# A change to a kernel

A Trainium2 kernel in raw Bass for eight cores. Each change is traced through the code before it is run; then its result is given, and at the end why.

## The inputs

From the reference program:

~~~python
kernel_name = 'mk_adaln_d1_jaxref_1024_30a9f1'
~~~

The reference program's inputs, by name, type and shape, before any split over the cores:

~~~text
L0_attn_x: float32 [8, 4096, 1024]
L0_attn_ln1_w: float32 [1024]
L0_attn_ln1_b: float32 [1024]
L0_attn_q_w: float32 [1024, 1024]
L0_attn_q_b: float32 [1024]
L0_attn_k_w: float32 [1024, 1024]
L0_attn_k_b: float32 [1024]
L0_attn_v_w: float32 [1024, 1024]
L0_attn_v_b: float32 [1024]
L0_attn_o_w: float32 [1024, 1024]
L0_attn_o_b: float32 [1024]
L0_attn_ln2_w: float32 [1024]
L0_attn_ln2_b: float32 [1024]
L0_attn_fc_w: float32 [4096, 1024]
L0_attn_fc_b: float32 [4096]
L0_attn_proj_w: float32 [1024, 4096]
L0_attn_proj_b: float32 [1024]
L0_ffn_w_gate: float32 [4096, 1024]
L0_ffn_w_up: float32 [4096, 1024]
L0_ffn_w_down: float32 [1024, 4096]
L0_c: float32 [8, 1024]
L0_wmod: float32 [1024, 6144]
~~~

## The kernel

This version passes the check below. Parts that the changes do not touch are left out, as marked.

~~~python
import numpy as np
import ml_dtypes
from contextlib import ExitStack
import concourse.bass as bass
import concourse.mybir as mybir
from concourse.bass_utils import run_bass_kernel_spmd
F32 = mybir.dt.float32
BF16 = mybir.dt.bfloat16
F16 = mybir.dt.float16
FP8 = mybir.dt.float8e4
I32 = mybir.dt.int32
I8 = mybir.dt.int8
# ... lines 13 to 18 left out
KC = D // 128
EPS = 1e-5
TTOT = 4096
CX = 256
def build_nc(ttot=TTOT):
    NX = ttot // CX
    NP = NX
    NT = ttot // 128
    nc = bass.Bass("TRN2", target_bir_lowering=False)
    dr = {}
    def din(name, shape, dt=F32):
        dr[name] = nc.dram_tensor(name, list(shape), dt, kind="ExternalInput").ap()
# ... lines 31 to 43 left out
    out = nc.dram_tensor("out", [ttot, D], F32, kind="ExternalOutput").ap()
    def dscr(name, shape, dt):
        return nc.dram_tensor(name, list(shape), dt, kind="Internal").ap()
# ... lines 47 to 59 left out
    def at(name, kib, shape, dt=F32, extra=0):
        return nc.alloc_sbuf_tensor_at(name, list(shape), dt,
                                       offset=BASE + int(kib * 1024) + extra)
    def sem(name):
        return ctx.enter_context(nc.semaphore(name))
# ... lines 65 to 108 left out
    prep = [at("prep%d" % i, 160 + 2 * i, [128, 512]) for i in range(3)]
# ... lines 110 to 145 left out
    def sm(name, shape, dt=F32):
        n = int(np.prod(shape[1:])) * (4 if dt in (F32, I32) else 2)
        n = (n + 31) // 32 * 32
        t = nc.alloc_sbuf_tensor_at(name, list(shape), dt, offset=BASE + small[0])
# ... lines 150 to 173 left out
    rw = sm("rw", [128, 3])
# ... lines 175 to 186 left out
    TR = P[3][:, :].bitcast(BF16)
    XB = [P[0], P[1], P[2]]
    SA, SB, NUM, DEN = P[4], P[5], P[6], P[7]
# ... lines 190 to 192 left out
    UB = [P[1], P[2]]
# ... lines 194 to 220 left out
    ptr_mm = sem("ptr_mm"); pev_out = sem("pev_out")
    fc_mm = sem("fc_mm"); gelu_out = sem("gelu_out")
    pj_mm = sem("pj_mm"); pj_t = sem("pj_t"); pj_g = sem("pj_g"); pj_out = sem("pj_out")
    xp_in = [sem("xp_in%d" % j) for j in range(2)]
    x1_st = [sem("x1_st%d" % j) for j in range(2)]
# ... lines 226 to 232 stand in the diff
    fb_in = sem("fb_in")
    w_in = [sem("w_in%d" % j) for j in range(4)]
    dq_in = sem("dq_in");
    pt_st = [sem("pt_st%d" % b) for b in range(2)]
    a_in = [sem("a_in%d" % b) for b in range(2)]
# ... lines 238 to 241 left out
    s_s = sem("s_s")
# ... lines 243 to 263 left out
    for c in range(NX):
        for sl, kind in enumerate(slots(c)):
            n = slot_number(c, sl)
            if kind == "kq":
                xadd(("kq", c, n), kq_act, 16 * c + 2 * n + 2)
            elif kind == "v":
# ... lines 270 to 296 left out
    FCORD = list(range(16)) + list(range(24, 32)) + list(range(16, 24))
    PJPART = (0, 2, 3, 1)
    def hbt(c, j):
        return hb[(c % 4) * 2 + j]
    def x2_stored(c, j):
        return x2_st[2 * (c % 2) + j], 16 * (c // 2 + 1)
    bg = [[] for _ in range(NP)]
    stats = [("stat", w, b) for w in range(3) for b in range(64)]
# ... lines 305 to 318 stand in the diff
    def share(steps, chunks, room):
        done = 0
        for k, c in enumerate(chunks):
            upto = len(steps) * sum(room[:k + 1]) // sum(room)
            bg[c].extend(steps[done:upto])
            done = upto
    share(stats, list(range(CS + 1)), [5] + [10] * CS)
    tch = list(range(CS + 1, CT + 1))
    share(tern, tch, [6 if c in MODC else 10 for c in tch])
    bgflat = [st for c in range(NP) for st in bg[c]]
# ... lines 329 to 331 left out
    nterns = {}
    tcount = 0
    for q, st in enumerate(bgflat):
        if st[0] == "tern":
            nterns[q] = tcount
            tcount += 1
    def tern_slot(n):
        return n % 4 if n < NFIRST else n % 8
# ... lines 340 to 347 left out
    for n in range(192):
        w, b = tern[n][1:]
        sl = tern_slot(n)
        free = []
        if sl in last_in:
            w0, b0 = tern[last_in[sl]][1:]
            if w0 or g_group(b0)[1] != 1:
                free.append((w8_st[sl], 16 * stored[sl]))
            if w0 == 0:
                free.append((t_sum, 4 * g_group(b0)[0] + 4))
# ... lines 358 to 365 left out
    for q, st in enumerate(bgflat):
# ... lines 367 to 373 left out
    def bg_src(s):
        kind, w, b = s
        if kind == "mod":
# ... lines 377 to 382 left out
    def bg_parts(c):
        lo, hi = bgbase[c], bgbase[c + 1]
        n = hi - lo
        if c == 0:
            cut = [0, 0, 0]
        elif c in MODC:
            cut = [0, 4, 16]
        else:
            cut = [0, n // 4, n // 2]
        rest = n - cut[2]
        cut += [cut[2] + rest // 4, cut[2] + rest // 2, cut[2] + 3 * rest // 4, n]
        return [range(lo + cut[i], lo + cut[i + 1]) for i in range(6)]
# ... lines 395 to 403 left out
    with nc.Block() as block:
        @block.sync
        def _(s):
# ... lines 407 to 545 left out
            def bg_store(q):
                kind, w, b = bgflat[q]
                if kind == "tern":
                    sl = tern_slot(nterns[q])
# ... lines 550 to 561 left out
            def g_store(q):
                kind, w, b = bgflat[q]
                if kind == "tern" and w == 0 and g_group(b)[1] == 3:
                    m = g_group(b)[0]
                    s.wait_ge(t_sum, 4 * m + 4)
                    for x in range(4):
                        s.dma_start(out=scr_g7[m % 4, :, GT1 + x, m // 4, :], in_=tt[x][:]
                                    ).then_inc(tt_st, 16)
            def bg_loads(qs):
                for q in qs:
                    if q >= 3:
                        s.wait_ge(prep_used, q - 2)
                    s.dma_start(out=prep[q % 3][:], in_=bg_src(bgflat[q])
                                ).then_inc(prep_in[q % 3], 16)
# ... lines 576 to 579 left out
            def x1_load(i):
                s.wait_ge(x1_st[i % 2], 16 * (i // 2 + 1))
                if i < 4:
                    last = (2 * NP - 2) % 4
                    s.wait_ge(pj_out, 4 * NP if i in (last, last + 1) else 4 * (NP - 1))
                else:
                    s.wait_ge(f_xq, i - 3)
                s.dma_start(out=x1r[i % 4][:], in_=scr_x1[128 * i:128 * (i + 1), :]
                            ).then_inc(x2_in[i % 4], 16)
# ... lines 589 to 595 left out
            def a_load(i, x):
                tile = 2 * i + x // 2
                s.wait_ge(pt_st[x % 2], 16 * (tile + 1))
                if i == 0:
                    s.wait_ge(f_u, 8 * NT - 12 + 4 * (x // 2))
                elif i == 1:
# ... lines 602 to 607 stand in the diff
                parts = bg_parts(c)
                if c > 0 and c + 1 < NP:
                    x2_load(2 * (c + 1))
                    x2_load(2 * (c + 1) + 1)
                for j in range(2):
                    if c > 0:
                        s.wait_ge(x1_st[j], 16 * c)
                    else:
                        s.wait_ge(*x2_stored(NX - 1, j))
                    s.dma_start(out=xp[j][:], in_=xtile(2 * c + j)).then_inc(xp_in[j], 16)
# ... lines 618 to 623 stand in the diff
                        g_store(q)
                    s.wait_ge(row_st, 64)
                    for sl in range(8):
                        s.wait_ge(w8_st[sl], 16 * stored[sl])
                    s.wait_ge(tt_st, 64 * 16)
# ... lines 629 to 636 stand in the diff
                            s.dma_start(out=Uw[:, 2 * j + h, :, :], in_=scr_u8[j + 4 * h]
                                        ).then_inc(w_in[j], 16)
                    s.wait_ge(fc_mm, 32 * NP)
                    for j in range(2):
                        s.dma_start(out=G7[:, j], in_=scr_g7[j]).then_inc(w_in[j], 16)
                for pi in range(2, 6):
                    bg_loads(parts[pi])
                    for m in range(2):
                        if c == MODC[m] + 1 and pi == 5:
                            s.wait_ge(mod_fix, 17 + m)
                            s.dma_start(out=scr_mod[m:m + 1, :], in_=acc[0:1, :]
                                        ).then_inc(row_st, 16)
                    if pi % 2 == 1:
                        j = (pi - 2) // 2
                        i = 2 * c + j
# ... lines 652 to 657 stand in the diff
            def pt_store(tile, half):
                s.wait_ge(f_pT, 4 * tile + 2 * half + 2)
                s.dma_start(out=scr_p[tile, half], in_=pT[half][:]).then_inc(pt_st[half], 16)
            def dq_load(m):
                if m > 0:
                    s.wait_ge(t_sum, 64 + 4 * m)
                s.dma_start(out=dq[:], in_=scr_dq[:, m]).then_inc(dq_in, 16)
            def dt_store(m):
                s.wait_ge(t_sum, 64 + 4 * m + 4)
                s.dma_start(out=scr_dt[:, m], in_=dt[:]).then_inc(tt_st, 16)
            def d_load(g, group):
                if g == 0:
                    s.wait_ge(tt_st, TT0 + 16 * 16)
                s.wait_ge(g_p, 7 * (group + 1))
                for dst, src in (((DB11, scr_dq[:, :, 0, :]),),
                                 ((DT2, scr_dt[:, :, 1, :]), (DB21, scr_dq[:, :, 2, :])),
# ... lines 674 to 681 stand in the diff
                sums = DM0 <= i < DM0 + 8
                m = 2 * (i - DM0)
                if last:
                    for j in range(4):
                        x1_again(j)
# ... lines 687 to 705 left out
                if more:
                    x1_load(2 * i + 4)
# ... lines 708 to 711 left out
                if more:
                    x1_load(2 * i + 5)
# ... lines 714 to 727 left out
            for i in range(NT // 2):
                more = i + 2 < NT // 2
                if more:
# ... lines 731 to 733 left out
                if more:
# ... lines 735 to 737 left out
                if more:
# ... lines 739 to 741 left out
                if more:
# ... lines 743 to 746 left out
        def _(g):
# ... lines 748 to 830 left out
            def y_mod(t):
# ... lines 832 to 835 left out
                g.tensor_tensor(out=xs[:], in0=xs[:], in1=cb1[:], op=ALU.mult).then_inc(y_h, 1)
# ... lines 837 to 849 left out
            def d_sums(m):
                g.wait_ge(dq_in, 16 * (m + 1))
                if m > 0:
                    g.wait_ge(tt_st, TT0 + 16 * m)
                b11, b12, b21, b22 = (dq[:, y, :] for y in range(4))
                t1, t2, t3, t4 = (dt[:, x, :] for x in range(4))
                g.tensor_tensor(out=t1, in0=b12, in1=b11, op=ALU.subtract, saturate=False
                                ).then_inc(t_sum, 1)
                g.tensor_tensor(out=t3, in0=b22, in1=b12, op=ALU.subtract, saturate=False
                                ).then_inc(t_sum, 1)
                g.wait_ge(t_sum, 64 + 4 * m + 1)
                g.tensor_tensor(out=t2, in0=b22, in1=t1, op=ALU.subtract, saturate=False
                                ).then_inc(t_sum, 1)
                g.wait_ge(t_sum, 64 + 4 * m + 3)
                g.tensor_tensor(out=t4, in0=b21, in1=t2, op=ALU.subtract, saturate=False
                                ).then_inc(t_sum, 1)
# ... lines 866 to 884 left out
        def _(t):
            t.wait_ge(silu_done, 1)
            mb = [P[0], P[1], P[2], P[4]]
            for kc in range(KC):
                t.wait_ge(wm_in[kc % 3], 16 * (kc // 3 + 1))
                for n in range(4):
                    mm = t.matmul(out=mb[n][:], lhsT=siluc[:, kc:kc + 1].broadcast_to((128, 128)),
                                  rhs=wm[kc % 3][:, 512 * n:512 * (n + 1)],
                                  start=(kc == 0), stop=(kc == KC - 1))
                mm.then_inc(wm_used, 1)
            def tr_half(src, r):
                for kc in range(4 * r, 4 * r + 4):
                    o = (kc % 4) * CX
                    for j in range(2):
                        mm = t.transpose(out=TR[:, o + 128 * j:o + 128 * j + 128],
                                         in_=src[j][:, 128 * kc:128 * (kc + 1)],
                                         identity=ident[:])
                return mm
# ... lines 903 to 916 left out
            def xbank(kind, c, i):
                u = xidx[(kind, c, i)]
# ... lines 919 to 922 left out
            def attn_S(a):
# ... lines 924 to 929 left out
                for gi in range(4):
                    g = 4 * st + gi
                    for th, bank, done in ((0, SA, at_SA), (1, SB, at_SB)):
                        mm = t.matmul(out=bank[:, 128 * gi:128 * (gi + 1)],
# ... lines 934 to 936 left out
                        if gi == 3:
                            mm.then_inc(done, 1)
            def attn_ND(a):
# ... lines 940 to 953 left out
                for gi in range(4):
                    for th, smx in ((0, s0), (1, s1)):
                        mm = t.matmul(out=NUM[64 * th:64 * th + 64, 128 * gi:128 * (gi + 1)],
                                      lhsT=Vg[:, 16 * th + 4 * st + gi, :],
                                      rhs=smx[:, 128 * gi:128 * (gi + 1)], start=True, stop=True)
                mm.then_inc(at_nd, 1)
# ... lines 960 to 964 left out
            def o_use(c, n):
# ... lines 966 to 969 left out
                for kc in range(KC):
                    mm = t.matmul(out=bank[:], lhsT=amid[c % 2][:, kc, 128 * j:128 * (j + 1)],
                                  rhs=Wo[:, kc, 512 * hf:512 * (hf + 1)],
                                  start=(kc == 0), stop=(kc == KC - 1))
                mm.then_inc(o_mm, 1)
            def fc_use(c, u, bank):
                xt = xn2T[c % 2]
                for b in range(2):
                    oc = FCORD[2 * u + b]
# ... lines 979 to 986 left out
                    for kc in range(KC):
                        mm = t.matmul(out=bank[:, CX * b:CX * b + CX],
                                      lhsT=Wt[:, kc, f0:f0 + 128], rhs=xt[:, kc, :],
                                      start=(kc == 0), stop=(kc == KC - 1))
                    mm.then_inc(fc_mm, 1)
            for c in range(NX):
# ... lines 993 to 996 left out
                for sl, kind in enumerate(slots(c)):
# ... lines 998 to 1004 left out
                    if kind == "kq":
# ... lines 1006 to 1011 left out
                        for b in range(2):
                            fb = 2 * (n % 4) + b
                            for kc in range(KC):
                                if sl == 0 and b == 0 and kc == 4:
                                    t.wait_ge(ev_out, 8 * c + 8)
                                mm = t.matmul(out=bank[:, CX * b:CX * b + CX],
# ... lines 1018 to 1020 left out
                            mm.then_inc(kq_mm, 1)
                    elif kind == "v":
# ... lines 1023 to 1026 left out
                        for kc in range(KC):
                            mm = t.matmul(out=bank[:], lhsT=xt[:, kc, 128 * j:128 * (j + 1)],
                                          rhs=Wv[:, kc, 512 * hf:512 * (hf + 1)],
                                          start=(kc == 0), stop=(kc == KC - 1))
                        mm.then_inc(v_mm, 1)
# ... lines 1032 to 1058 left out
            def tr_pairs(bank, w0, src, q):
                words = src[:, 1024 * q:1024 * (q + 1)].bitcast(BF16)
# ... lines 1061 to 1071 left out
            def pbank(kind, c, i):
                w = pidx[(kind, c, i)]
# ... lines 1074 to 1076 left out
            def pj_mms(c, u, bank, kcs, first, last):
                j, n = u // 2, u % 2
                for kc in kcs:
                    mm = t.matmul(out=bank[:], lhsT=hid[:, (kc + 16) % 32, 128 * j:128 * (j + 1)],
                                  rhs=PJ[:, kc, 512 * n:512 * (n + 1)],
                                  start=(kc == first), stop=(kc == last))
                return mm
            t.wait_ge(gelu_out, 32)
            for k, r in enumerate(PJPART):
# ... lines 1086 to 1089 left out
                for u in range(4):
                    if k == 0:
                        t.wait_ge(*p0free[u])
                    mm = pj_mms(0, u, P0B[u], range(8 * r, 8 * r + 8), 0, 15)
                    if k == 3:
                        mm.then_inc(pj_mm, 1)
                        if u in (0, 2):
                            tr_p(1, u // 2)
            for c in range(1, NP):
                t.wait_ge(pev_out, 8 * c + 8)
                for u in range(16):
                    fc_use(c, u, pbank("f", c, u))
                    if c == CS + 1 and u == 9:
                        t.wait_ge(sum_step, 1)
                        t.matmul(out=P[7][:, 0:3], lhsT=onecol[:].broadcast_to((128, 128)),
                                 rhs=ptot[:], start=True, stop=True).then_inc(sum_mm, 1)
                for u in range(4):
# ... lines 1107 to 1113 left out
                                     rhs=acc[:, 256 * u:256 * u + 512], start=True, stop=True
                                     ).then_inc(mod_mm, 1)
                    bank = pbank("p", c, u)
                    if u == 0:
                        for q in range(8):
                            t.wait_ge(gelu_out, 32 * c + 4 * q + 4)
# ... lines 1120 to 1129 stand in the diff
                    if u < 2 and c + 1 < NP:
                        tr_p(c + 1, u)
            def tr_act(tile, half):
                hh = 2 * tile + half
                i, y = tile // 2, tile % 2
                t.wait_ge(f_pq, 8 * i + max(PQ[y, 2 * half], PQ[y, 2 * half + 1]))
                if i == NT // 2 - 1:
                    bank = LASTB[2 * y + half]
                    if 2 * y + half == 1:
                        t.wait_ge(pev_out, 8 * NP + NT)
                    elif y == 1:
                        t.wait_ge(f_p, 8 * NT)
                else:
                    bank = P[7]
                if hh == 0:
                    t.wait_ge(mod_ev, 8)
                else:
                    t.wait_ge(f_pT, 2 * hh)
                tr_pairs(bank, 0, pqb[y], 2 * half)
                tr_pairs(bank, 512, pqb[y], 2 * half + 1).then_inc(f_tp, 1)
            def g_product(bank, lhs, j, x, first=True):
                for r in range(4):
                    mm = t.matmul(out=bank[:], lhsT=lhs[:, r, :], rhs=G7[:, j, x, r, :],
                                  start=(first and r == 0), stop=(r == 3),
                                  skip_group_check=not first)
                mm.then_inc(g_p, 1)
            X, V, Z, W = WB[0]
            for i in range(NT // 2):
# ... lines 1158 to 1160 left out
                more = i + 1 < NT // 2
                for j in range(4):
# ... lines 1163 to 1170 left out
                    if i > 0 and j == 1:
                        tr_act(2 * i - 2, 0)
                    elif i > 0 and j == 3:
                        tr_act(2 * i - 1, 1)
                    if j == 0:
                        t.wait_ge(s_s, 4 * i + 2)
# ... lines 1177 to 1184 left out
                    if j == 0:
                        t.wait_ge(s_s, 4 * i + 3)
# ... lines 1187 to 1192 left out
                    g_product(X, A12, j, GB21, first=False)
                    if j == 0:
                        t.wait_ge(s_s, 4 * i + 4)
# ... lines 1196 to 1199 left out
                    if i > 0 and j == 2:
                        tr_act(2 * i - 1, 0)
                    for y in range(4):
# ... lines 1203 to 1207 left out
                        for kc in range(KC):
                            mm = t.matmul(out=UB[l % 2][:], lhsT=(XA, XB2)[y // 2][:, kc, :],
                                          rhs=Uw[:, 2 * j + y % 2, kc, :],
                                          start=(kc == 0), stop=(kc == KC - 1))
                        mm.then_inc(f_u, 1)
                        if more and j == 3 and y == 0:
                            tr_xq(2 * i + 2)
                            tr_xq(2 * i + 3)
                        if i > 0 and j == 1 and y == 1:
                            tr_act(2 * i - 2, 1)
            def product(bank, lhs, rhs, first=True):
                for m in range(16):
                    mm = t.matmul(out=bank[:], lhsT=lhs[:, m, :], rhs=rhs[:, m, :],
                                  start=(first and m == 0), stop=(m == 15),
                                  skip_group_check=not first)
                mm.then_inc(g_p, 1)
            for i in range(NT // 2):
# ... lines 1225 to 1237 left out
                product(X, A11, DB11)
                t.wait_ge(s_s, 2 * NT + 4 * i + 3)
                if i == 0:
                    t.wait_ge(w_in[1], 48 + 32)
                    t.wait_ge(f_c, 4 * NG - 1)
# ... lines 1243 to 1253 stand in the diff
                    t.wait_ge(f_c, 4 * NG + 3 * (i - 2) + 1)
                product(W, S1, DT1)
                if i == 0:
                    t.wait_ge(f_c, 4 * NG)
                    tr_act(NT - 2, 1)
                elif i >= 2:
                    t.wait_ge(f_c, 4 * NG + 3 * (i - 2) + 3)
# ... lines 1261 to 1272 stand in the diff
        def _(v):
            v.memset(ones64[:], 1.0)
            v.memset(onecol[:], 1.0)
            v.memset(epsc[:], EPS)
            v.memset(halfc[:], -0.5).then_inc(init_done, 1)
# ... lines 1278 to 1291 left out
            def ln_center(i):
# ... lines 1293 to 1296 left out
                v.scalar_tensor_tensor(out=hbt(c, j)[:], in0=xr[j][:], scalar=mv[j][:, 0:1],
                                       in1=g1[:], op0=ALU.subtract, op1=ALU.mult
                                       ).then_inc(ln_t, 1)
            def ln_scale(i):
# ... lines 1301 to 1303 left out
                v.scalar_tensor_tensor(out=hbt(c, j)[:], in0=hbt(c, j)[:], scalar=rs[j][:],
                                       in1=sa[:], op0=ALU.mult, op1=ALU.add).then_inc(ln_h, 1)
# ... lines 1306 to 1317 left out
            def ln_nbias(i):
# ... lines 1319 to 1322 left out
                v.scalar_tensor_tensor(out=nb[j][:], in0=mv2[j][:, 0:1], scalar=-1.0,
                                       in1=rs2[j][:], op0=ALU.mult, op1=ALU.mult
# ... lines 1325 to 1348 left out
            def p_nbias(i):
# ... lines 1350 to 1355 left out
                v.scalar_tensor_tensor(out=nb[j][:], in0=mv[j][:, 0:1], scalar=-1.0,
                                       in1=rs[j][:], op0=ALU.mult, op1=ALU.mult
# ... lines 1358 to 1410 left out
            def masks(a):
# ... lines 1412 to 1414 left out
                v.tensor_tensor(out=Sm[0][:], in0=SA[:], in1=mask[:], op=ALU.mult
                                ).then_inc(at_mask, 1)
                v.wait_ge(at_SB, a + 1)
                v.tensor_tensor(out=Sm[1][:], in0=SB[:], in1=mask[:], op=ALU.mult
                                ).then_inc(at_mask, 1)
            def quotient(a):
# ... lines 1421 to 1430 left out
                v.tensor_tensor(
# ... lines 1432 to 1435 left out
                    op=ALU.mult).then_inc(at_num, 1)
# ... lines 1437 to 1444 left out
            def ga_step(q):
# ... lines 1446 to 1448 left out
                if q % 16 < 2:
                    v.tensor_scalar(out=dst, in0=gring[q % 4][:], scalar1=siluc[:, 0:1],
                                    scalar2=None, op0=ALU.mult).then_inc(gx_step, 1)
                else:
                    v.wait_ge(gx_step, q - 1)
                    v.scalar_tensor_tensor(out=dst, in0=gring[q % 4][:],
                                           scalar=siluc[:, kc:kc + 1], in1=dst, op0=ALU.mult,
                                           op1=ALU.add).then_inc(gx_step, 1)
            def signed(dst, f0):
                for hf in range(2):
                    hs = slice(512 * hf, 512 * (hf + 1))
                    v.scalar_tensor_tensor(out=gsc[0][:], in0=dst[:, hs], scalar=-1.0,
                                           in1=dst[:, hs], op0=ALU.mult, op1=ALU.max
                                           ).then_inc(mod_fix, 1)
                    v.tensor_scalar(out=gsc[1][:], in0=dst[:, hs], scalar1=0.0, scalar2=2.0,
                                    op0=ALU.is_ge, op1=ALU.mult).then_inc(mod_fix, 1)
# ... lines 1465 to 1468 left out
                    v.scalar_tensor_tensor(out=dst[:, hs], in0=gsc[1][:], scalar=-1.0,
                                           in1=gsc[0][:], op0=ALU.add, op1=ALU.mult
# ... lines 1471 to 1581 left out
            def g_sums(m, q):
# ... lines 1583 to 1585 left out
                if m > 0:
                    v.wait_ge(tt_st, 64 * m)
                v.tensor_tensor(out=t1[:], in0=b12[:], in1=b11[:], op=ALU.subtract, saturate=False
                                ).then_inc(t_sum, 1)
                v.tensor_tensor(out=t3[:], in0=b22[:], in1=b12[:], op=ALU.subtract, saturate=False
                                ).then_inc(t_sum, 1)
                v.wait_ge(t_sum, 4 * m + 1)
                v.tensor_tensor(out=t2[:], in0=b22[:], in1=t1[:], op=ALU.subtract, saturate=False
                                ).then_inc(t_sum, 1)
                v.wait_ge(t_sum, 4 * m + 3)
                v.tensor_tensor(out=t4[:], in0=b21[:], in1=t2[:], op=ALU.subtract, saturate=False
                                ).then_inc(t_sum, 1)
            def bg_step(q):
                kind, w, b = bgflat[q]
                v.wait_ge(prep_in[q % 3], 16 * (q // 3 + 1))
                src = prep[q % 3]
                if kind == "mod":
# ... lines 1603 to 1605 left out
                    if b < 2:
# ... lines 1607 to 1609 left out
                        v.tensor_scalar(out=dst, in0=src[:], scalar1=siluc[:, 0:1], scalar2=None,
                                        op0=ALU.mult).then_inc(acc_step, 1)
                    else:
                        v.wait_ge(acc_step, k - 1)
                        v.scalar_tensor_tensor(out=dst, in0=src[:], scalar=siluc[:, kc:kc + 1],
                                               in1=dst, op0=ALU.mult, op1=ALU.add
                                               ).then_inc(acc_step, 1)
                    v.wait_ge(acc_step, k + 1)
                    v.sem_inc(prep_used, 1)
                elif kind == "stat":
                    v.tensor_reduce(out=psums[:, 64 * w + b:64 * w + b + 1], in_=src[:], axis=AX,
                                    op=ALU.add, apply_absolute_value=True).then_inc(prep_used, 1)
# ... lines 1622 to 1630 stand in the diff
                        v.wait_ge(row_st, 64)
                    v.tensor_scalar(out=pf8[tern_slot(n)][:], in0=si, scalar1=1.0, scalar2=-1.0,
                                    op0=ALU.min, op1=ALU.max, saturate=False
                                    ).then_inc(prep_used, 1)
                    if w == 0 and g_group(b)[1] == 3:
                        g_sums(g_group(b)[0], q)
# ... lines 1637 to 1642 left out
            def pj_evac(c, u):
# ... lines 1644 to 1655 left out
                v.tensor_tensor(out=xs, in0=xs, in1=gat[:, hs], op=ALU.mult).then_inc(pj_g, 1)
# ... lines 1657 to 1668 left out
            def y_stats(tl):
                y = tl % 2
                xs = x1r[tl % 4]
                v.wait_ge(x2_in[tl % 4], 8 * NP + 16 * (tl // 4 + 1))
                if tl >= 2:
                    v.wait_ge(ln_ag, LN0 + tl - 1)
                v.bn_stats(out=yst[y][:, 0, :], in_=xs[:, 0:512])
                v.bn_stats(out=yst[y][:, 1, :], in_=xs[:, 512:1024]).then_inc(ln_st, 1)
# ... lines 1677 to 1682 left out
            def y_nbias(tl):
# ... lines 1684 to 1687 left out
                v.scalar_tensor_tensor(out=ynb[y][:], in0=ymv[y][:, 0:1], scalar=-1.0,
                                       in1=yrs[y][:], op0=ALU.mult, op1=ALU.mult
                                       ).then_inc(ln_nb, 1)
            def y_max(tl):
                y = tl % 2
                v.wait_ge(y_h, 2 * tl + 2)
                if tl >= 2:
                    v.wait_ge(f_sc, 6 * (tl - 1))
                v.tensor_reduce(out=fm_[y][:], in_=x1r[tl % 4][:], axis=AX, op=ALU.max,
                                apply_absolute_value=True).then_inc(f_sc, 1)
            def y_factors(tl):
                y = tl % 2
                v.wait_ge(f_sc, 6 * tl + 1)
                v.tensor_scalar(out=fm_[y][:], in0=fm_[y][:], scalar1=1e-5, scalar2=None, op0=ALU.max
                                ).then_inc(f_sc, 1)
                v.wait_ge(f_sc, 6 * tl + 2)
                v.reciprocal(out=fr_[y][:], in_=fm_[y][:]).then_inc(f_sc, 1)
                v.tensor_scalar(out=gs[:, tl:tl + 1], in0=fm_[y][:], scalar1=mw[:, 0:1],
                                scalar2=1.0 / 127.0, op0=ALU.mult, op1=ALU.mult).then_inc(f_sc, 1)
                v.tensor_scalar(out=us[:, tl:tl + 1], in0=fm_[y][:], scalar1=mw[:, 1:2],
                                scalar2=1.0 / 127.0, op0=ALU.mult, op1=ALU.mult).then_inc(f_sc, 1)
                v.wait_ge(f_sc, 6 * tl + 3)
                if tl >= 2:
                    v.wait_ge(f_xq, tl - 1)
                v.tensor_scalar(out=fs_[y][:], in0=fr_[y][:], scalar1=127.0, scalar2=None,
                                op0=ALU.mult).then_inc(f_sc, 1)
            def x_sum(i, x):
                XA, XB2 = XAB[i % 2]
                S1, S2, S3, S4 = S4x[i % 2]
                if x == 0:
# ... lines 1718 to 1722 left out
                    v.tensor_tensor(out=S1[:], in0=XB2[:, 0:4, :], in1=XB2[:, 4:8, :], op=ALU.add
                                    ).then_inc(s_s, 1)
                elif x == 1:
                    v.wait_ge(s_s, 4 * i + 1)
                    v.tensor_tensor(out=S2[:], in0=S1[:], in1=XA[:, 0:4, :], op=ALU.subtract
                                    ).then_inc(s_s, 1)
                elif x == 2:
                    v.tensor_tensor(out=S3[:], in0=XA[:, 0:4, :], in1=XB2[:, 0:4, :],
                                    op=ALU.subtract).then_inc(s_s, 1)
                else:
                    v.wait_ge(s_s, 4 * i + 2)
                    v.tensor_tensor(out=S4[:], in0=XA[:, 4:8, :], in1=S2[:], op=ALU.subtract
                                    ).then_inc(s_s, 1)
            for c in range(NP):
                parts = bg_parts(c)
# ... lines 1738 to 1742 left out
                else:
# ... lines 1744 to 1750 left out
                    for q in parts[0]:
# ... lines 1752 to 1755 left out
                    for q in parts[1]:
                        bg_step(q)
                    if c == CS + 1:
                        v.wait_ge(sum_mm, 1)
                        v.tensor_scalar(out=mw[:], in0=P[7][:, 0:3], scalar1=1.0 / float(D * INNER),
                                        scalar2=1e-5, op0=ALU.mult, op1=ALU.max
                                        ).then_inc(sum_step, 1)
                        v.wait_ge(sum_step, 2)
                        v.reciprocal(out=rw[:], in_=mw[:]).then_inc(sum_step, 1)
                        v.wait_ge(sum_step, 3)
# ... lines 1766 to 1768 left out
                else:
                    for step in (y_stats, y_aggr, y_nbias):
                        step(0)
                        step(1)
                for u in range(4):
# ... lines 1774 to 1787 stand in the diff
                    v.wait_ge(prep_used, bgbase[c + 1])
                    v.tensor_reduce(out=ptot[:], in_=psums[:, :].rearrange("p (w b) -> p w b", w=3),
                                    axis=AX, op=ALU.add).then_inc(sum_step, 1)
            def e_sum(k):
                v.wait_ge(g_p, 7 * k + 2)
# ... lines 1793 to 1813 left out
            def p_block(k, y):
# ... lines 1815 to 1822 left out
                v.tensor_tensor(out=pb_[y // 2][:, 512 * n:512 * (n + 1)],
                                in0=(gS, gK, gE[k % 2], gF)[y][:], in1=UB[l % 2][:], op=ALU.mult
# ... lines 1825 to 1832 left out
            def p_scale(tl):
# ... lines 1834 to 1838 left out
                v.tensor_scalar(out=pM[y][:], in0=pM[y][:], scalar1=us[:, tl:tl + 1], scalar2=1e-5,
                                op0=ALU.mult, op1=ALU.max).then_inc(f_M, 1)
                v.wait_ge(f_M, 6 * tl + 2)
                v.reciprocal(out=pr_[y][:], in_=pM[y][:]).then_inc(f_M, 1)
                v.tensor_scalar(out=sc[:, tl:tl + 1], in0=pM[y][:], scalar1=mw[:, 2:3],
                                scalar2=1.0 / 127.0, op0=ALU.mult, op1=ALU.mult).then_inc(f_M, 1)
# ... lines 1845 to 1847 left out
                v.tensor_scalar(out=pfac[y][:], in0=pr_[y][:], scalar1=us[:, tl:tl + 1],
                                scalar2=127.0, op0=ALU.mult, op1=ALU.mult).then_inc(f_M, 2)
            def a_sum(i, x):
                A11, A12, A21, A22, S1, S2, S4 = Ap[i % 2]
                if x == 0:
# ... lines 1853 to 1859 left out
                    v.tensor_tensor(out=S1[:], in0=A21[:], in1=A22[:], op=ALU.add
                                    ).then_inc(s_s, 1)
                elif x == 1:
                    v.tensor_tensor(out=A21[:], in0=A11[:], in1=A21[:], op=ALU.subtract
                                    ).then_inc(s_s, 1)
                elif x == 2:
                    v.wait_ge(s_s, 2 * NT + 4 * i + 1)
                    if i >= 2:
                        v.wait_ge(g_p, w_after(i - 2, 6))
                    v.tensor_tensor(out=S2[:], in0=S1[:], in1=A11[:], op=ALU.subtract
                                    ).then_inc(s_s, 1)
                else:
                    v.wait_ge(s_s, 2 * NT + 4 * i + 3)
# ... lines 1873 to 1876 left out
                    v.tensor_tensor(out=S4[:], in0=A12[:], in1=S2[:], op=ALU.subtract
                                    ).then_inc(s_s, 1)
            def d_out(k, src, tile, n):
# ... lines 1880 to 1883 left out
                v.scalar_tensor_tensor(out=yb[:], in0=src[:], scalar=sc[:, tile:tile + 1],
                                       in1=gbt[:, hs], op0=ALU.mult, op1=ALU.mult
# ... lines 1886 to 1918 left out
            for i in range(NT // 2):
                k = 4 * i
                ta, tb = 2 * i + 2, 2 * i + 3
                more = i + 1 < NT // 2
# ... lines 1923 to 1928 left out
                    p_max(k - 1, 3)
                c12_sum(k)
                c21_sum(k)
                if i > 0:
                    p_scale(2 * i - 1)
# ... lines 1934 to 1945 stand in the diff
                if more:
                    y_aggr(ta)
                    y_aggr(tb)
                c12_sum(k + 1)
                c21_sum(k + 1)
                p_block(k + 1, 0)
                p_max(k + 1, 0)
                if more:
                    y_nbias(ta)
# ... lines 1955 to 1960 left out
                if more:
                    y_max(ta)
                c12_sum(k + 2)
                c21_sum(k + 2)
                if more:
                    y_factors(ta)
# ... lines 1967 to 1970 left out
                if more:
                    y_max(tb)
                h_sum(k + 3)
                if more:
                    y_factors(tb)
# ... lines 1976 to 1981 left out
                if more:
# ... lines 1983 to 1998 left out
        def _(a):
            a.wait_ge(cfm_in, 16)
            a.preload_act_table_set("silu_and_others")
            a.activation(out=siluc[:], in_=cfm[:], func=AF.Silu).then_inc(silu_done, 1)
            a.wait_ge(consts_in, 16 * NCONST)
            def xn_tile(i):
# ... lines 2005 to 2008 left out
                a.activation(out=xn[j][:], in_=hbt(c, j)[:], func=AF.Identity, bias=nb[j][:],
                             scale=rs2[j][:]).then_inc(xn_out, 1)
            def xn2_tile(i):
# ... lines 2012 to 2018 left out
                a.activation(out=xn2[j][:], in_=x2r[i % 4][:], func=AF.Identity, bias=nb[j][:],
                             scale=rs[j][:]).then_inc(xn2_out, 1)
            def evac(c, kc):
                o = (kc % 4) * CX
                a.wait_ge(tr_mm, 2 * c + kc // 4 + 1)
                a.activation(out=xnT[c % 2][:, kc, :], in_=TR[:, o:o + CX], func=AF.Identity,
                             bias=ln1b[:, kc:kc + 1], scale=ln1w[:, kc:kc + 1]
                             ).then_inc(ev_out, 1)
            def evac_p(c, kc):
                o = (kc % 4) * CX
                a.wait_ge(ptr_mm, 2 * c + kc // 4 + 1)
                a.activation(out=xn2T[c % 2][:, kc, :], in_=TR[:, o:o + CX], func=AF.Identity,
                             bias=ln2b[:, kc:kc + 1], scale=ln2w[:, kc:kc + 1]
                             ).then_inc(pev_out, 1)
            def recip(m):
# ... lines 2034 to 2038 left out
                a.activation(out=rec[:], in_=rec[:], func=AF.Exp, scale=-1.0).then_inc(at_rec, 1)
# ... lines 2040 to 2053 left out
            def evac4(c, r):
                for kc in range(4 * r, 4 * r + 4):
                    if c < NX:
                        evac(c, kc)
                    else:
                        evac_p(0, kc)
            a.preload_act_table_set("natural_log_exp_and_others")
# ... lines 2061 to 2064 left out
            for c in range(NX):
# ... lines 2066 to 2090 left out
                    evac4(c + 1, 0)
                exp_relu(c, 6)
                if c == 0:
                    evac4(c + 1, 1)
                exp_relu(c, 7)
                if c > 0:
# ... lines 2097 to 2104 stand in the diff
                    else:
                        bank = PB[pidx[("f", c, u)] % 6]
                    a.wait_ge(fc_mm, 32 * c + 2 * u + 2)
                    if c == 0 and u == 8:
                        for j in range(2):
                            a.wait_ge(*x2_stored(NX - 3, j))
                    for b in range(2):
# ... lines 2112 to 2122 stand in the diff
                                        "p (a t e) -> p a e t", t=128, e=2),
                                    func=AF.Identity)
            def xh_tile(tl):
                xs = x1r[tl % 4]
                a.wait_ge(ln_nb, LN0 + tl + 1)
                a.activation(out=xs[:], in_=xs[:], func=AF.Identity, bias=ynb[tl % 2][:],
                             scale=yrs[tl % 2][:]).then_inc(xn2_out, 1)
            def xq_tile(tl):
# ... lines 2131 to 2135 left out
                a.activation(out=xq[tl % 2][:], in_=x1r[tl % 4][:], func=AF.Identity,
                             scale=fs_[tl % 2][:]).then_inc(f_xq, 1)
# ... lines 2138 to 2147 left out
            def x_copy(k):
# ... lines 2149 to 2153 left out
                a.activation(out=gE[k % 2][:], in_=WB[0][0][:], func=AF.Identity).then_inc(f_e, 1)
            def w_copy(k):
# ... lines 2156 to 2158 left out
                a.activation(out=gF[:], in_=WB[0][3][:], func=AF.Identity).then_inc(f_e, 1)
            def silu11(k):
# ... lines 2161 to 2163 left out
                a.activation(out=gS[:], in_=WB[0][0][:], func=AF.Silu,
                             scale=gs[:, k // 4 * 2:k // 4 * 2 + 1]).then_inc(f_sg, 1)
            def silu_in(k, y):
# ... lines 2167 to 2174 left out
                a.activation(out=buf[:], in_=buf[:], func=AF.Silu, scale=gs[:, tl:tl + 1]
                             ).then_inc(f_sg, 1)
            def quant(tl, q):
# ... lines 2178 to 2183 left out
                a.activation(out=pqb[y][:, 1024 * q:1024 * (q + 1)],
                             in_=pb_[y][:, 1024 * q:1024 * (q + 1)], func=AF.Identity,
                             scale=pfac[y][:]).then_inc(f_pq, 1)
# ... lines 2187 to 2191 left out
                    a.wait_ge(pj_out, 4 * NP)
                bank = P[7] if tl < NT - 2 else LASTB[2 * (tl % 2) + half]
                unpack(pT[half][:, 8 * h:8 * h + 8, :], bank, 256 * h).then_inc(f_pT, 1)
            def e1_copy(i):
                a.wait_ge(g_p, w_after(i, 1))
# ... lines 2197 to 2209 stand in the diff
                for j in range(4):
                    k = 4 * i + j
                    x_copy(k)
                    if i > 0:
                        if j == 0:
                            quant(ta - 2, 2)
                        else:
                            pT_part(*((ta - 2, 0), (ta - 2, 1), (tb - 2, 1))[j - 1], 0)
                    w_copy(k)
                    if i > 0:
                        if j == 0:
                            quant(ta - 2, 1)
                        else:
                            pT_part(*((ta - 2, 0), (ta - 2, 1), (tb - 2, 1))[j - 1], 1)
                    silu11(k)
                    if more and j == 3:
# ... lines 2226 to 2228 left out
                    if i > 0 and j == 0:
                        quant(tb - 2, 0)
                        quant(tb - 2, 2)
                        quant(ta - 2, 3)
                    if j == 1:
                        if i > 0:
                            quant(tb - 2, 1)
                        if more:
                            xh_tile(ta + 2)
# ... lines 2238 to 2240 left out
                    if j == 2:
# ... lines 2242 to 2244 left out
                        if more:
                            xq_tile(ta + 2)
                    if j == 3:
                        if more:
                            xqT_tile(ta + 2)
                            xqT_tile(tb + 2)
                        quant(ta, 0)
# ... lines 2252 to 2291 left out
def kernel(**inputs):
# ... lines 2293 to 2296 left out
    res = run_bass_kernel_spmd(nc, in_maps, core_ids=list(range(ncores)))
    outs = [np.asarray(res.results[b]["out"]) for b in range(ncores)]
    return np.stack(outs, axis=0).astype(np.float32)
~~~

## The check

Each version is built for the chip and then run in the instruction-level simulator with its race detector on. The run must end, and the outputs must be finite and agree with the reference within bounds. A version can fail by a data race, a semaphore race, a deadlock, NaN or inf, wrong values, a read of memory that it has not written, or a refusal by the build. The simulator fills memory that was never written with NaN and refuses most reads of bytes that still belong to an earlier tile.

## Change 1, to the kernel above

~~~diff
--- before.py
+++ after.py
@@ -226,7 +226,7 @@
     prep_in = [sem("prep_in%d" % i) for i in range(3)]
     prep_used = sem("prep_used"); prep_int = sem("prep_int")
     w8_st = [sem("w8_st%d" % i) for i in range(8)]
-    t_sum = sem("t_sum"); tt_st = sem("tt_st")
+    t_sum = sem("t_sum"); prep_act = sem("prep_act"); tt_st = sem("tt_st")
     acc_step = sem("acc_step"); mod_mm = sem("mod_mm"); mod_ev = sem("mod_ev")
     mod_fix = sem("mod_fix"); row_st = sem("row_st")
     sum_step = sem("sum_step"); sum_mm = sem("sum_mm")
@@ -305,14 +305,14 @@
     ud = [("tern", w, b) for w in (1, 2) for b in range(64)]
     gq = [("tern", 0, 8 * (r + 4 * (y // 2)) + cc + 4 * (y % 2))
           for r in range(4) for cc in range(4) for y in range(4)]
-    NFIRST = 85
+    NFIRST = 74
     tern = ud[:NFIRST]
     rest = ud[NFIRST:]
     for m in range(16):
         tern += gq[4 * m:4 * m + 4]
         tern += rest[len(rest) * m // 16:len(rest) * (m + 1) // 16]
     CT = NP - 2
-    CS = (CT + 1) * 7 // 16
+    CS = (CT + 1) * 6 // 16
     MODC = [CS + 1, CS + 3]
     for m in range(2):
         bg[MODC[m]].extend([("mod", m + 1, kc * 2 + hf) for kc in range(8) for hf in range(2)])
@@ -602,6 +602,8 @@
                     s.wait_ge(f_pq, 4 * NT - 2)
                 else:
                     s.wait_ge(g_p, w_after(i - 2, (1, 2, 7, 4)[x]))
+                    if i == 2 and x == 1:
+                        s.wait_ge(s_s, 2 * NT + 4)
                 s.dma_start(out=Ap[i % 2][x][:], in_=scr_p[tile, x % 2]
                             ).then_inc(a_in[i % 2], 16)
             for c in range(NP):
@@ -618,6 +620,8 @@
                 bg_loads(parts[0])
                 bg_loads(parts[1])
                 if c == NP - 1:
+                    x1_load(0)
+                    x1_load(1)
                     for q in range(len(bgflat) - 4, len(bgflat)):
                         if q >= len(bgflat) - 3:
                             bg_store(q)
@@ -629,8 +633,6 @@
                     for t, r in ((sbt, 0), (cb1, 1), (gbt, 2)):
                         s.dma_start(out=t[:], in_=scr_mod[r:r + 1, :].partition_broadcast(128)
                                     ).then_inc(fb_in, 16)
-                    x1_load(0)
-                    x1_load(1)
                     s.wait_ge(fc_mm, 32 * (NP - 1) + 16)
                     for j in range(4):
                         for h in range(2):
@@ -652,6 +654,8 @@
                         s.wait_ge(pj_out, 4 * c + 2 * j + 2)
                         s.dma_start(out=scr_x1[128 * i:128 * (i + 1), :], in_=xp[j][:]
                                     ).then_inc(x1_st[j], 16)
+            x1_load(2)
+            x1_load(3)
             s.wait_ge(pj_mm, 4 * NP)
             for j in range(2, 4):
                 s.dma_start(out=G7[:, j], in_=scr_g7[j]).then_inc(w_in[j], 16)
@@ -674,8 +678,6 @@
                                  ((DT1, scr_dt[:, :, 0, :]), (DT3, scr_dt[:, :, 2, :])),
                                  ((DB22, scr_dq[:, :, 3, :]), (DT4, scr_dt[:, :, 3, :])))[g]:
                     s.dma_start(out=dst[:], in_=src).then_inc(w_in[g], 16)
-            x1_load(2)
-            x1_load(3)
             for i in range(NT // 2):
                 last = i == NT // 2 - 1
                 more = 2 * i + 4 < NT
@@ -1120,10 +1122,10 @@
                             mm = pj_mms(c, u, bank, FCORD[4 * q:4 * q + 4], FCORD[0], FCORD[31])
                     else:
                         if c == NP - 1 and u == 2:
-                            pj_mms(c, u, bank, FCORD[:24], FCORD[0], FCORD[31])
+                            pj_mms(c, u, bank, FCORD[:8], FCORD[0], FCORD[31])
                             tr_xq(0)
                             tr_xq(1)
-                            mm = pj_mms(c, u, bank, FCORD[24:], FCORD[0], FCORD[31])
+                            mm = pj_mms(c, u, bank, FCORD[8:], FCORD[0], FCORD[31])
                         else:
                             mm = pj_mms(c, u, bank, FCORD, FCORD[0], FCORD[31])
                     mm.then_inc(pj_mm, 1)
@@ -1243,11 +1245,10 @@
                 elif i >= 2:
                     t.wait_ge(f_c, 4 * NG + 3 * (i - 2) + 2)
                 product(V, S2, DT2)
-                if i == 0:
-                    tr_act(NT - 2, 0)
                 t.wait_ge(f_e, 2 * NG + i + 1)
                 product(X, A12, DB21, first=False)
                 if i == 0:
+                    tr_act(NT - 2, 0)
                     t.wait_ge(w_in[2], 48 + 32)
                     t.wait_ge(f_e, 2 * NG)
                 elif i >= 2:
@@ -1261,12 +1262,11 @@
                 product(Z, S3, DT3)
                 if i == 0:
                     tr_act(NT - 1, 0)
+                    tr_act(NT - 1, 1)
                     t.wait_ge(w_in[3], 48 + 32)
                 t.wait_ge(s_s, 2 * NT + 4 * i + 4)
                 t.wait_ge(w_u, 3 * i + 1)
                 product(V, S4, DB22)
-                if i == 0:
-                    tr_act(NT - 1, 1)
                 t.wait_ge(w_u, 3 * i + 3)
                 product(Z, A22, DT4)
         @block.vector
@@ -1622,9 +1622,12 @@
                 else:
                     n = nterns[q]
                     si = src[:, :].bitcast(I32)
-                    v.tensor_scalar(out=si, in0=src[:], scalar1=rw[:, w:w + 1], scalar2=None,
-                                    op0=ALU.mult).then_inc(prep_int, 1)
-                    v.wait_ge(prep_int, n + 1)
+                    if n < NFIRST:
+                        v.tensor_scalar(out=si, in0=src[:], scalar1=rw[:, w:w + 1], scalar2=None,
+                                        op0=ALU.mult).then_inc(prep_int, 1)
+                        v.wait_ge(prep_int, n + 1)
+                    else:
+                        v.wait_ge(prep_act, n - NFIRST + 1)
                     for rel, val in tern_free[n]:
                         v.wait_ge(rel, val)
                     if n == NFIRST:
@@ -1774,14 +1777,16 @@
                     for m in range(2):
                         if c == MODC[m] + 1 and u % 2 == 0:
                             mod_finish(m + 1, u // 2)
+                    if c == NP - 1 and u == 0:
+                        y_max(0)
+                        y_factors(0)
                     pj_evac(c, u)
                     for q in parts[2 + u]:
                         bg_step(q)
                     if c == NP - 1 and u == 0:
-                        for tl in range(2):
-                            y_max(tl)
-                            y_factors(tl)
-                    if c == NP - 1 and u == 2:
+                        y_max(1)
+                        y_factors(1)
+                    if c == NP - 1 and u == 1:
                         for x in range(4):
                             x_sum(0, x)
                 if c == CS:
@@ -1934,12 +1939,14 @@
                 for y in range(2):
                     p_block(k, y)
                     p_max(k, y)
-                if more:
+                if more and i > 0:
                     y_stats(ta)
                 for y in range(2, 4):
                     p_block(k, y)
                     p_max(k, y)
                 e_sum(k + 1)
+                if i == 0:
+                    y_stats(ta)
                 if more:
                     y_stats(tb)
                 h_sum(k + 1)
@@ -2097,8 +2104,18 @@
                     evac4(c + 1, 1)
                 if c > 0:
                     recip(a0 + 3)
+            def bg_round(q):
+                kind, w, b = bgflat[q]
+                if kind == "tern" and nterns[q] >= NFIRST:
+                    src = prep[q % 3]
+                    a.wait_ge(prep_in[q % 3], 16 * (q // 3 + 1))
+                    a.wait_ge(sum_step, 3)
+                    a.activation(out=src[:, :].bitcast(I32), in_=src[:], func=AF.Identity,
+                                 scale=rw[:, w:w + 1]).then_inc(prep_act, 1)
             a.preload_act_table_set("gelu_and_others")
             for c in range(NP):
+                parts = bg_parts(c)
+                first = list(parts[0]) + list(parts[1])
                 for u in range(16):
                     if c == 0:
                         bank = XB[xidx[("f", 0, u)] % 3]
@@ -2112,11 +2129,20 @@
                         oc = FCORD[2 * u + b]
                         a.activation(out=hid[:, (oc + 16) % 32, :], in_=bank[:, CX * b:CX * b + CX],
                                      func=AF.Gelu, bias=fcb[:, oc:oc + 1]).then_inc(gelu_out, 1)
+                    if u >= 4:
+                        for q in first[len(first) * (u - 4) // 12:len(first) * (u - 3) // 12]:
+                            bg_round(q)
                 if c + 1 < NP:
                     xn2_tile(2 * (c + 1))
                     xn2_tile(2 * (c + 1) + 1)
-                    for kc in range(KC):
-                        evac_p(c + 1, kc)
+                    for r in range(2):
+                        for q in parts[2 + r]:
+                            bg_round(q)
+                        for kc in range(4 * r, 4 * r + 4):
+                            evac_p(c + 1, kc)
+                    for pi in range(4, 6):
+                        for q in parts[pi]:
+                            bg_round(q)
             def unpack(out, bank, w0):
                 return a.activation(out=out.rearrange("p (a e) t -> p a e t", e=2),
                                     in_=bank[:, w0:w0 + 256].bitcast(I8).rearrange(
@@ -2197,13 +2223,13 @@
                 if i > 0:
                     a.wait_ge(w_u, 3 * i - 2)
                 a.activation(out=e1[:], in_=WB[i % 2][0][:], func=AF.Identity).then_inc(f_e, 1)
-            a.preload_act_table_set("silu_and_others")
             xh_tile(0)
             xh_tile(1)
             xq_tile(0)
             xq_tile(1)
             xqT_tile(0)
             xqT_tile(1)
+            a.preload_act_table_set("silu_and_others")
             for i in range(NT // 2):
                 ta, tb = 2 * i, 2 * i + 1
                 more = i + 1 < NT // 2
~~~

### Trace

**1. The diff, hunk by hunk.**
- New semaphore `prep_act`.
- `NFIRST` 85 to 74. This changes `tern`, `tern_slot`, and `pf8` slot reuse.
- `CS` uses 6/16 rather than 7/16. This moves `MODC`, the stat and tern shares, and the sum step.
- `a_load`: extra wait `s_s >= 2*NT+4` for `i == 2, x == 1`.
- Sync: `x1_load(0..1)` go before the last tern stores, and `x1_load(2..3)` go right after the chunk loop.
- PE: `tr_xq(0..1)` after `FCORD[:8]` rather than `[:24]`. `tr_act(NT-2,0)` goes behind the X/A12 product. `tr_act(NT-1,1)` goes before the V/S4 product.
- Vector: terns from `NFIRST` on are no longer scaled here. `y_max`/`y_factors` straddle `pj_evac(15,0)`. `x_sum(0,*)` runs at u=1. `y_stats(2)` runs later at i=0.
- ACT: `bg_round` scales `prep` in place to int32. The silu preload goes later.

**2. The new schedule in numbers.** NP=16, CT=14, CS=15*6//16=5, `MODC=[6,8]`. Stats occupy chunks 0..5, with rooms 5+50=55. Terns occupy chunks 6..14, with rooms 6,10,6,10 and then five of 10, total 82. Cumulative terns are 192*6//82=14, 192*16//82=37, 192*22//82=51, 192*32//82=74, and 192*42//82=98. `rest` holds 54, and 74+64+54=192, so nothing is lost.

**3. Can the wait at `n == NFIRST` hang?** The Vector runs `v.wait_ge(row_st, 64)` at n=74. Sync issues the last modulation row at `c == MODC[m] + 1 and pi == 5`, which is chunk 9. By step 2, n=74 is the first tern of chunk 10. The row store of chunk 9 therefore precedes the loads of chunk 10 on sync, and the Vector has finished chunk 9. One smaller `NFIRST` would have put the wait inside chunk 9; 74 is exactly the boundary.

**4. Is `rw` ready, and are the mods still first?** For c in `MODC` the cut is `[0, 4, 16]`, so parts 0 and 1 of chunk 6 are the 16 mod steps. The Vector then takes `sum_mm` and computes `mw` and `rw` (`sum_step` 2, 3). `ptot` closes at c=5 with value 1, and PE's matmul is at c=6, u=9. On ACT, `bg_round` waits `sum_step >= 3` before reading `rw`.

**5. Slots.** n=72,73 use slots 0,1; 74,75 use 2,3; 76..79 use 4..7. A group of four consecutive terns has four distinct slots in n%8. `tern_free` and `stored` are derived from `tern`, so they follow the constant.

**6. In-place rounding on ACT.** The DMA fills `prep[q%3]`. ACT waits `prep_in >= 16*(q//3+1)`, writes the same 4-byte elements as int32, and increments `prep_act`. The Vector waits `n - NFIRST + 1`. ACT visits q ascending, so the k-th increment is the k-th tern. The Vector's clamp increments `prep_used`, and the next load waits `prep_used >= q-2`. No access is unordered.

The numeric form is `fma(x, scale, 0)` in fp32 with one rounding, which the Trainium skill (ScalarE activation tables) gives for the affine step. Identity with a 1-ULP budget could move a value only within 1 ULP of a half. `xq_tile` and `quant` already rely on ACT Identity with a pointer scale.

**7. Coverage.** For u=4..15 the slices `len*(u-4)//12 .. len*(u-3)//12` cover parts 0 and 1. Parts 2..5 follow when `c+1 < NP`. Chunk 15 has no background steps, so every n from 74 to 191 is rounded once.

**8. Does ACT waiting on loads close a cycle?** Take chunk 10.
- The Vector reaches its part 2 after `pj_evac(10,0)`. That needs PE's u=0, which needs all gelus of chunk 10. ACT has issued these already.
- PE then runs `tr_p(11,0)`, fed by `xn2_tile`, which ACT runs before the rounds. Next is u=1, whose product comes before `tr_p(11,1)`. The Vector's part 3 therefore sees `pj_evac(10,1)`.
- The Vector's part 4 needs PE's u=2, behind `tr_p(11,1)`. That transpose needs the first four `evac_p`, which ACT runs before part 3.
- Parts 4 and 5 come after all `evac_p`.
- Sync waits `pj_out` between parts 3 and 4, given by `pj_evac(10,1)`.

No cycle appears.

**9. Chunk 15, sync.** `x1_load(0)` waits `pj_out >= 60`, meaning chunks 0..14 are evacuated. `pj_evac(14,3)` precedes part 5 of chunk 14, so it needs none of the last three stores now issued later. Earlier slots were stored while loads went on. `x1_load(2)` waits `pj_out >= 64`, which the store at c=15, pi=5 has already waited for.

**10. Chunk 15, Vector.** `y_max(0)` precedes `pj_evac(15,0)` and waits `y_h >= 2`. That needs `xh_tile(0)` on ACT, after the gelus of chunk 15, and the modulation broadcasts, after `tt_st`. Neither needs `pj_evac(15,0)`. The GpSimd stream before `y_mod(0)` is left out, so a wait there on `pj_out` 61 cannot be excluded.

`x_sum(0,0)` at u=1 needs `tr_xq` inside PE's u=2. PE reaches it if its bank's earlier use is a gelu bank: with six banks rotating, the use six before p-2 is fc u=12. `f_sc` order stays max0, factors0, max1, factors1.

**11. Main loop start.** `y_stats(2)` moves behind `e_sum(1)` but stays before `y_stats(3)` and `y_aggr(2)`. The `ln_st` order is unchanged, and `more` is true at i=0.

**12. PE tail.** Now `t.wait_ge(f_e, 2*NG + i + 1)` stands before `tr_act(NT-2,0)`. Could ACT hold `e1_copy(0)` behind the unpack of (30,0)? In the passing code that wait already stood before `tr_act(NT-2,1)`, so the copy precedes the unpack of (30,1). Its place relative to (30,0) is in ACT's left-out tail.

`tr_act(31,1)` waits `f_pT >= 126`, the unpack of (31,0), whose transposes are issued just before it. Its bank is guarded by `f_p >= 8*NT`.

**13. Added wait.** Does `s_s >= 2*NT+4` hang? `a_sum(0,3)` supplies it from `Ap[0]`, loaded by `a_load(0,*)`, and its printed wait is `s_s` +3. It orders the overwrite of A12 behind `S4 = A12 - S2`, a read that the `g_p` wait alone need not cover.

**14. Table preload.** The Trainium skill (ScalarE) says copy and identity are in every set, so Identity under the gelu set is served.

**15. Weighing.** No printed line shows a fault. The riskiest new access is ACT's in-place write of `prep`, closed by `prep_in`, by `v.wait_ge(prep_act, n - NFIRST + 1)` and by `prep_used` before the reload. What remains is a possible hang in left-out streams (steps 10 and 12). The numbers 74 and chunk 10 fit exactly, and the extra `a_load` wait covers the A12 read of step 13. The forecast is that the version passes.

Verdict before the run: it passes the check (chance of passing: 70 in 100).

### Result

The version passed the check. It also gave the right result on a Trainium2 chip.

## Why change 1 passed

A near version deadlocked:

~~~text
DeadlockException: Deadlock detected!
simulate(): machine quiescent with 5 timeline(s) still parked — deadlock:
  Core 0: ACT is stuck at I-35336 (EventSemaphore, just before kernel.py:2111): sum_step (Sem215) is 3 and must be >= 4. Everything found on this core that adds to it has run; DVE I-26890 (Reciprocal, kernel.py:1765) is the last in program order.
  Core 0: PL is stuck at I-3537 (EventSemaphore, just before kernel.py:757): ln_ag (Sem123) is 56 and must be >= 57. DVE I-27765 (BNStatsAggregate, kernel.py:1346) would add 1, but comes 178 instructions after I-27587, where DVE is stuck; 39 more instructions would add to it.
[cut]
~~~

From that version to this one:

~~~diff
--- before.py
+++ after.py
@@ -603,4 +603,6 @@
                 else:
                     s.wait_ge(g_p, w_after(i - 2, (1, 2, 7, 4)[x]))
+                    if i == 2 and x == 1:
+                        s.wait_ge(s_s, 2 * NT + 4)
                 s.dma_start(out=Ap[i % 2][x][:], in_=scr_p[tile, x % 2]
                             ).then_inc(a_in[i % 2], 16)
@@ -2108,5 +2110,5 @@
                     src = prep[q % 3]
                     a.wait_ge(prep_in[q % 3], 16 * (q // 3 + 1))
-                    a.wait_ge(sum_step, 4)
+                    a.wait_ge(sum_step, 3)
                     a.activation(out=src[:, :].bitcast(I32), in_=src[:], func=AF.Identity,
                                  scale=rw[:, w:w + 1]).then_inc(prep_act, 1)
~~~

The easiest place to break was the new wait on ACT before it scales a tern block by `rw`. Three printed Vector instructions add to `sum_step`: the `ptot` reduction at `c == CS`, then the `tensor_scalar` into `mw`, then `v.reciprocal(out=rw[:], in_=mw[:]).then_inc(sum_step, 1)`. The total is 3, and the third increment belongs to the instruction that writes `rw`. So `a.wait_ge(sum_step, 3)` asks for exactly the producer's count.

The near version had `a.wait_ge(sum_step, 4)` there. Its message says `sum_step` "is 3 and must be >= 4", that everything found that adds to it has run, and that the Reciprocal is the last. ACT therefore parked for good. The rule comes from the code and the message: a wait above the total of all increments never ends. The Vector likely parked behind it at `v.wait_ge(prep_act, n - NFIRST + 1)`; the message does not name that wait. The GpSimd wait on `ln_ag` is a consequence, since its next increment comes after the instruction where the Vector is stuck.

The other differing line, `s.wait_ge(s_s, 2 * NT + 4)`, orders the reload of A12 behind `S4 = A12 - S2` of `a_sum(0, 3)`. No run of a version without that line but with the threshold 3 is shown here.

The trace in hindsight. Step 4 decided it: it counted `sum_step` to 2 and 3 in the Vector stream and set ACT's wait against `rw`'s own increment. Step 13 gave the right reason for the other differing line: `a_sum(0,3)` raises `s_s` to `2*NT+4`, which is 68. The shares of step 2 recount to 14, 37, 51, 74 and 98.

The result settles the doubts left open in steps 10 and 12: neither the unseen GpSimd lines ahead of `y_mod(0)` nor the unseen ACT tail hangs. Steps 8, 9, 10 and 12 rested partly on left-out lines. The rounding doubt of step 6 is settled by the simulator's bounds and, separately, by the right result on the chip.

To carry over. When an engine gains a wait on another engine's step counter before it reads an operand, list every increment of that semaphore and check that the threshold is at least the count made by the instruction that writes the operand, and no more than the total.
